# A change to a kernel

A Trainium2 kernel in raw Bass. Each change is traced through the code before it is run; then its result is given, and at the end why.

## The inputs

The reference program's inputs, by name, type and shape:

~~~text
x: float32 [8, 256, 256]
ctx_1024: float32 [8, 77, 256]
L0_xattn_Wq: float32 [256, 256]
L0_xattn_Wk: float32 [256, 256]
L0_xattn_Wv: float32 [256, 256]
L0_xattn_gate: float32 [1, 16, 1, 1]
L0_xattn_ln_g: float32 [256]
L0_xattn_ln_b: float32 [256]
L0_xattn_Wp: float32 [256, 256]
L0_xattn_bp: float32 [256]
L0_ffn_ln1_weight: float32 [256]
L0_ffn_ln1_bias: float32 [256]
L0_ffn_ln2_weight: float32 [256]
L0_ffn_ln2_bias: float32 [256]
L0_ffn_qkv_weight: float32 [384, 256]
L0_ffn_proj_weight: float32 [256, 256]
L0_ffn_router_weight: float32 [16, 256]
L0_ffn_moe_w1: float32 [16, 512, 256]
L0_ffn_moe_w2: float32 [16, 256, 512]
~~~

## The kernel

This version passes the check below. Parts that the changes do not touch are left out, as marked.

~~~python
from contextlib import ExitStack
import numpy as np
import concourse.bass as bass
import concourse.mybir as mybir
F32 = mybir.dt.float32
F16 = mybir.dt.float16
BF16 = mybir.dt.bfloat16
U32 = mybir.dt.uint32
ALU = mybir.AluOpType
ACT = mybir.ActivationFunctionType
AX = mybir.AxisListType
P = 128
B, N, DIM = 8, 256, 256
HALVES = N // P
CTX = 77
H, HD = 16, 16
KV_H = 4
REP = H // KV_H
# ... lines 19 to 21 left out
NT = B * N // P
E, TOP, FFN = 16, 2, 512
CAP = -(-B * N * TOP * 5 // (E * 4))
TRASH = E * CAP
EPS = 1e-5
SCALE = HD ** -0.5
QKV = (H + 2 * KV_H) * HD
PAIRS = H // 2
GROUP = 8
PARTS = 4
STACK = PARTS * HD
ROWS = STACK + 2
VW = HD + 1
# ... lines 35 to 41 left out
def wait(eng, semaphore, value):
    if not isinstance(value, int) or value > 0:
        eng.wait_ge(semaphore, value)
def hold(eng, held, semaphore, value):
    eng.wait_ge(semaphore, value)
    eng.sem_inc(held, 1)
class Own:
    def __init__(self, eng, semaphore, base):
        self.eng, self.semaphore, self.base, self.n = eng, semaphore, base, 0
    def step(self, instruction):
        instruction.then_inc(self.semaphore, 1)
        self.n += 1
    def settle(self):
        self.eng.wait_ge(self.semaphore, self.base + self.n)
def heads(ap):
    return ap.rearrange("p (h d) -> p h d", d=HD)
def cross_attention(nc, sb, sem, s):
    ps = s.ps
    xn = sb("xn", [P, HALVES, DIM])
# ... lines 61 to 63 left out
    qs = [sb(f"qs{i}", [ROWS, H, N], F16) for i in range(2)]
    ks = [sb(f"ks{i}", [ROWS, H, KEYS], F16) for i in range(2)]
    vh = [sb(f"vh{i}", [P, 3, H, VW], F16) for i in range(2)]
    vl = [sb(f"vl{i}", [P, 3, H, VW], F16) for i in range(2)]
    v0f = sb("v0f", [CTX, DIM])
    tv0 = [sb(f"tv0{i}", [P, DIM]) for i in range(2)]
    nmx = sb("nmx", [P, HALVES, H], F16)
# ... lines 71 to 74 left out
    rs = sb("rs", [P, HALVES, H])
    o32 = sb("o32", [P, HALVES, DIM])
    ob = sb("ob", [P, HALVES, DIM], BF16)
    z = sb("z", [P, HALVES, DIM])
# ... lines 79 to 101 left out
    with nc.Block() as block:
        @block.sync
        def _(sp):
            s.stacks = list(zip(qs, ks))
            s.load_constants(sp)
            def stack(dst, src, g, rows):
                for r in rows:
                    sp.dma_start(dst[r * HD:(r + 1) * HD, g * GROUP:(g + 1) * GROUP, :],
                                 src[:, g, :]).then_inc(stacked, 16)
# ... lines 111 to 144 left out
        def _(pool):
# ... lines 146 to 159 left out
            def add_bias(b):
                pool.wait_ge(xn_done, b + 1)
                for t in range(HALVES):
                    i = pool.tensor_tensor(s.x1[:, HALVES * b + t, :], s.x1[:, HALVES * b + t, :],
                                           s.bp_sb[:], ALU.add)
                i.then_inc(bias_added, 1)
            def hi(b, p):
# ... lines 167 to 170 left out
                pool.tensor_scalar(ph[p % 2][:, 0:2, :], pf[p % 2][:, 0:2, :], 1.0, 0.0, ALU.mult,
                                   ALU.add).then_inc(p_hi, 1)
                hold(pool, held_pool, exped, 3 * t + 3)
                pool.tensor_scalar(ph[p % 2][0:CTX_SOFT, 2, :], pf[p % 2][0:CTX_SOFT, 2, :], 1.0, 0.0,
                                   ALU.mult, ALU.add).then_inc(p_hi, 1)
                pool.wait_ge(p_hi, 2 * t + 2)
                pool.tensor_tensor(pl[p % 2][0:CTX_SOFT, 2, :], pf[p % 2][0:CTX_SOFT, 2, :],
                                   ph[p % 2][0:CTX_SOFT, 2, :], ALU.subtract).then_inc(ctx_lo, 1)
# ... lines 179 to 199 left out
        def _(pe):
            def transposes(src, bank):
                for f in range(2):
                    for t in range(HALVES):
                        i = pe.transpose(ps[:, bank, f * N + t * P:f * N + (t + 1) * P],
                                         src[:, t, f * P:(f + 1) * P], s.id32[:])
# ... lines 206 to 229 left out
            def project_v(a, c):
# ... lines 231 to 234 left out
                for n in range(2):
                    for f in range(2):
                        i = pe.matmul(ps[:, 7, n * DIM:(n + 1) * DIM], xct[:, f, n * P:(n + 1) * P],
                                      s.wv_sb[:, f, :], start=f == 0, stop=f == 1)
                i.then_inc(v_ps, 1)
            def project_ctx_v(a):
                pe.wait_ge(v_lo, 2 * a + 1)
                for f in range(2):
                    i = pe.matmul(ps[0:CTX, 7, 0:DIM], xct[:, f, N:KEYS], s.wv_sb[:, f, :],
                                  start=f == 0, stop=f == 1)
                i.then_inc(v_ps, 1)
            def spread_v0(a):
                pe.wait_ge(v0_done, a + 1)
                pe.wait_ge(v_lo, 2 * a + 2)
                pe.matmul(ps[:, 7, 0:DIM], s.ctx0_sb[:], v0f[:], start=True, stop=True).then_inc(v0_ps, 1)
# ... lines 250 to 288 left out
            def values(b, par, p, e):
# ... lines 290 to 296 left out
                for q in range(HALVES):
                    n = 0
                    for left, right in ((ph, vh), (ph, vl), (pl, vh)):
                        for c in range(3):
                            k = P if c < 2 else CTX_SOFT
                            slab, at = (e, c * N) if c < 2 else (2, e * N)
                            i = pe.matmul(ps[:, 5 + q, h * VW:(h + 1) * VW],
                                          left[p % 2][0:k, slab, at + q * P:at + (q + 1) * P],
                                          right[par][0:k, c, h, :], start=n == 0, stop=n == 8)
# ... lines 306 to 315 left out
            def project_out(c):
                pe.wait_ge(zt_done, 2 * c + 2)
                for t in range(HALVES):
                    for f in range(2):
                        i = pe.matmul(ps[:, 7, t * DIM:(t + 1) * DIM], zt[:, f, t * P:(t + 1) * P],
# ... lines 321 to 336 left out
            def iteration(b, a, c, par):
                odd = 1 - par
                for p in range(PAIRS):
# ... lines 340 to 347 left out
                    def value(e):
                        if p == 0 and c is not None:
                            values(c, odd, PAIRS - 1, e)
                        elif p > 0 and b is not None:
                            values(b, par, p - 1, e)
# ... lines 353 to 406 left out
        def _(act):
            def copy(dst, src):
                return act.activation(dst, src, ACT.Copy)
# ... lines 410 to 420 left out
            def split_v(a, par):
                act.wait_ge(v_ps, 2 * a + 1)
                copy(vh[par][:, 0:2, :, 0:HD],
                     ps[:, 7, :].rearrange("p (c h d) -> p c h d", c=2, h=H)).then_inc(v_hi, 1)
            def split_ctx_v(a, par):
                act.wait_ge(v_ps, 2 * a + 2)
                copy(v0f[:], ps[0:CTX, 7, 0:DIM]).then_inc(v0_done, 1)
                copy(vh[par][0:CTX, 2, :, 0:HD], heads(ps[0:CTX, 7, 0:DIM])).then_inc(v_hi, 1)
# ... lines 429 to 432 left out
            def exponentials(b, p):
                t = PAIRS * b + p
                if not (isinstance(b, int) and t < 2):
                    act.wait_ge(p_lo, t - 1)
                    act.wait_ge(ctx_lo, t - 1)
                for e in range(2):
                    act.wait_ge(scores, 3 * t + e + 1)
                    act.activation(pf[p % 2][:, e, :], ps[:, e, :], ACT.Exp, scale=SCALE).then_inc(exped, 1)
                act.wait_ge(scores, 3 * t + 3)
                act.activation(pf[p % 2][0:CTX_SOFT, 2, :], ps[0:CTX_SOFT, 2, :], ACT.Exp,
                               scale=SCALE).then_inc(exped, 1)
            def affine(dst, gain, bias, done):
                for f in range(2):
                    act.activation(dst[:, f, :], ps[:, 7, f * N:(f + 1) * N], ACT.Identity,
                                   bias=bias[:, f:f + 1], scale=gain[:, f:f + 1]).then_inc(done, 1)
# ... lines 448 to 458 left out
            def store_qkv(c, t):
                act.wait_ge(qkv_ps, 2 * c + t + 1)
                copy(s.qkv[:, HALVES * c + t, :], ps[:, 7, 0:QKV]).then_inc(qkv_done, 1)
            def iteration(b, a, c, par):
                odd = 1 - par
                for p in range(PAIRS):
# ... lines 465 to 473 left out
                    if b is not None:
                        exponentials(b, p)
# ... lines 476 to 494 left out
            copy(s.id16[:], s.id32[:]).then_inc(s.id16_done, 1)
# ... lines 496 to 505 left out
        def _(dve):
            C_STEPS = 15
            def moments(own, src, bn, mv, ve, ready):
                for t in range(HALVES):
                    own.step(dve.bn_stats(bn[:, t, :], src(t)))
                hold(dve, held_dve, own.semaphore, own.base + own.n)
                for t in range(HALVES):
                    own.step(dve.bn_aggr(mv[:, t, :], bn[:, t, :]))
                own.settle()
                dve.tensor_scalar(ve[:], mv[:, :, 1], EPS, None, ALU.add).then_inc(ready, 1)
            def center(dst, src, mv, rstd):
                for t in range(HALVES):
                    i = dve.tensor_scalar(dst(t), src(t), mv[:, t, 0:1], rstd[:, t:t + 1], ALU.subtract,
                                          ALU.mult)
# ... lines 520 to 524 left out
            def norm_x(own, first, last):
                for t in range(first, last):
                    own.step(dve.bn_stats(bn_a[:, t, :], s.x1[:, t, :]))
                own.settle()
                for t in range(first, last):
                    own.step(dve.bn_aggr(mv_a[:, t, :], bn_a[:, t, :]))
                own.settle()
                dve.tensor_scalar(ve_a[:, first:last], mv_a[:, first:last, 1], EPS, None,
                                  ALU.add).then_inc(var_a, 1)
            def center_x(a):
                for t in range(HALVES):
                    n = HALVES * a + t
                    i = dve.tensor_scalar(xn[:, t, :], s.x1[:, n, :], mv_a[:, n, 0:1], rstd_a[:, n, :],
                                          ALU.subtract, ALU.mult)
                i.then_inc(xn_done, 1)
            def split_q(a):
                dve.wait_ge(q_hi, a + 1)
                dve.tensor_tensor(ql[:], ps[:, 7, :].rearrange("p (g n) -> p g n", g=2), qh[:],
                                  ALU.subtract).then_inc(q_lo, 1)
            def split_k(a, g):
                dve.wait_ge(k_hi, 2 * a + g + 1)
                dve.tensor_tensor(kl[:, g, :], ps[:, 7, 0:KEYS], kh[:, g, :],
                                  ALU.subtract).then_inc(k_lo, 1)
            def split_v(a, par):
                dve.wait_ge(v_hi, 2 * a + 1)
                dve.tensor_tensor(vl[par][:, 0:2, :, 0:HD],
                                  ps[:, 7, :].rearrange("p (c h d) -> p c h d", c=2, h=H),
                                  vh[par][:, 0:2, :, 0:HD], ALU.subtract).then_inc(v_lo, 1)
            def split_ctx_v(a, par):
                dve.wait_ge(v_hi, 2 * a + 2)
                dve.tensor_tensor(vl[par][0:CTX, 2, :, 0:HD], heads(ps[0:CTX, 7, 0:DIM]),
                                  vh[par][0:CTX, 2, :, 0:HD], ALU.subtract).then_inc(v_lo, 1)
            def gate_v0(a, par):
                dve.wait_ge(v0_ps, a + 1)
                dve.tensor_tensor(heads(tv0[par][:]), heads(ps[:, 7, 0:DIM]),
                                  s.tgate[:].unsqueeze(2).to_broadcast([P, H, HD]),
                                  ALU.mult).then_inc(tv0_done, 1)
            def max_unit(a, u):
                p, t = u // HALVES, u % HALVES
                dve.wait_ge(max_ps, UNITS * a + u + 1)
                dve.tensor_reduce(nmx[:, t, 2 * p:2 * p + 2], ps[:, 3:5, 0:SOFT], AX.X, ALU.max,
                                  negate=True).then_inc(max_done, 1)
            def lo(b, p):
                t = PAIRS * b + p
                dve.wait_ge(p_hi, 2 * t + 1)
                dve.tensor_tensor(pl[p % 2][:, 0:2, :], pf[p % 2][:, 0:2, :], ph[p % 2][:, 0:2, :],
                                  ALU.subtract).then_inc(p_lo, 1)
            def attended(own, c, par):
                dve.wait_ge(pv, PAIRS * c + PAIRS)
                out = ps[:, 5:7, 0:H * VW].rearrange("p q (h w) -> p q h w", w=VW)
                own.step(dve.reciprocal(rs[:], out[:, :, :, HD]))
                own.settle()
                for t in range(HALVES):
                    i = dve.tensor_tensor(heads(o32[:, t, :]), out[:, t, :, 0:HD],
                                          rs[:, t, :].unsqueeze(2).to_broadcast([P, H, HD]), ALU.mult)
                i.then_inc(pv_read, 1)
                dve.wait_ge(pv_read, c + 1)
                own.step(dve.tensor_tensor(ob[:], o32[:], tv0[par][:].unsqueeze(1).to_broadcast(
                    [P, HALVES, DIM]), ALU.add))
# ... lines 584 to 588 left out
            def residual(own, c):
                dve.wait_ge(wp_ps, c + 1)
                dve.wait_ge(bias_added, c + 1)
                for t in range(HALVES):
                    i = dve.tensor_tensor(s.x1[:, HALVES * c + t, :], ps[:, 7, t * DIM:(t + 1) * DIM],
                                          s.x1[:, HALVES * c + t, :], ALU.add)
                i.then_inc(wp_read, 1)
                hold(dve, held_dve, wp_read, c + 1)
                moments(own, rows(s.x1, c), bn_c, mv_c, ve_c, var_c)
            def second_norm(own, c):
                dve.wait_ge(rstd_c_done, 3 * c + 2)
                own.step(center(rows(s.hid, c), rows(s.x1, c), mv_c, rstd_c))
                hold(dve, held_dve, own_c, own.base + own.n)
                moments(own, rows(s.hid, c), bn_c, mv_c, ve_c, var_c)
            def center_second(c):
                dve.wait_ge(rstd_c_done, 3 * c + 3)
                center(part(z), rows(s.hid, c), mv_c, rstd_c).then_inc(y_done, 1)
# ... lines 606 to 650 left out
                        if p == 5:
                            center_second(c)
                    unit()
                    assert not units
                if own is not None:
                    assert own.n == C_STEPS, own.n
            own = Own(dve, own_a, 0)
            dve.wait_ge(s.x_in[0], 16)
            norm_x(own, 0, HALVES)
            dve.wait_ge(s.x_in[1], 16)
            norm_x(own, HALVES, NT)
            dve.wait_ge(rstd_a_done, 1)
            iteration(None, 0, None, 1)
            dve.wait_ge(rstd_a_done, 2)
            iteration(0, 1, None, 0)
            with dve.Fori(0, (B - 2) // 2) as i:
                for odd in (0, 1):
                    n = 2 * i + 1 + odd
                    iteration(n, n + 1, n - 1, 1 - odd)
            iteration(B - 1, None, B - 2, 1)
# ... lines 671 to 714 stand in the diff
            for half in range(HALVES):
# ... lines 716 to 837 stand in the diff
                    for f in range(2):
# ... lines 839 to 856 stand in the diff
    probs = sb("probs", [P, NT, E])
    best = sb("best", [P, NT, 8])
    which = sb("which", [P, NT, 8], U32)
    whichf = sb("whichf", [P, NT, TOP])
    hot = [sb(f"hot{k}", [P, NT, E]) for k in range(TOP)]
    both = sb("both", [P, NT, E])
    earlier = sb("earlier", [P, NT, E])
    place = sb("place", [P, NT, E])
    tmp = [sb(f"tmp_e{k}", [P, NT, E]) for k in range(2)]
    at, base, keep, row = ([sb(f"{n}{k}", [P, NT]) for k in range(TOP)] for n in ("at", "base", "keep", "row"))
    shifted, exp_done, both_done, counted = sem("shifted_e"), sem("exp_done_e"), sem("both_done"), sem("counted")
    own_e = sem("own_e")
    def over_experts(ap):
        return ap[:].unsqueeze(2).to_broadcast([P, NT, E])
    def over_tiles(ap):
        return ap[:].unsqueeze(1).to_broadcast([P, NT, E])
    with nc.Block() as block:
        @block.scalar
        def _(act):
            act.wait_ge(shifted, 1)
            act.activation(probs[:], probs[:], ACT.Exp).then_inc(exp_done, 1)
        @block.tensor
        def _(pe):
            pe.wait_ge(both_done, 1)
            pe.matmul(ps[:, 5, 0:NT * E], s.before_sb[:, 0, :], both[:].rearrange("p t e -> p (t e)"),
                      start=True, stop=True).then_inc(counted, 1)
            pe.matmul(ps[:, 6, 0:NT * E], s.before_sb[:, 1, :], both[:].rearrange("p t e -> p (t e)"),
                      start=True, stop=True).then_inc(counted, 1)
        @block.vector
        def _(dve):
            own = Own(dve, own_e, 0)
            def do(*instructions):
                for i in instructions:
                    own.step(i)
                own.settle()
            def tiles(bank):
                return ps[:, bank, 0:NT * E].rearrange("p (t e) -> p t e", e=E)
            do(dve.tensor_reduce(mx[:], tiles(4), AX.X, ALU.max))
            dve.tensor_tensor(probs[:], tiles(4), over_experts(mx), ALU.subtract).then_inc(shifted, 1)
            dve.wait_ge(exp_done, 1)
            do(dve.tensor_reduce(tot[:], probs[:], AX.X, ALU.add))
            do(dve.reciprocal(inv[:], tot[:]))
            do(dve.tensor_tensor(probs[:], probs[:], over_experts(inv), ALU.mult))
            do(*(dve.max(best[:, t, :], probs[:, t, :]) for t in range(NT)))
            do(*(dve.max_index(which[:, t, :], best[:, t, :], probs[:, t, :]) for t in range(NT)))
            do(dve.tensor_copy(whichf[:], which[:, :, 0:TOP]))
            do(*(dve.tensor_tensor(hot[k][:], over_tiles(s.experts_sb), over_experts(whichf[:, :, k]),
                                   ALU.is_equal) for k in range(TOP)))
            dve.tensor_tensor(both[:], hot[0][:], hot[1][:], ALU.add).then_inc(both_done, 1)
            do(dve.memset(earlier[:, 0, :], 0.0))
            dve.wait_ge(counted, 2)
            for t in range(1, NT):
                do(dve.tensor_tensor(earlier[:, t, :], tiles(6)[:, t - 1, :], earlier[:, t - 1, :], ALU.add))
            do(dve.tensor_tensor(place[:], tiles(5), earlier[:], ALU.add))
            for k in range(TOP):
                do(dve.tensor_tensor(tmp[0][:], hot[k][:], place[:], ALU.mult),
                   dve.tensor_tensor(tmp[1][:], hot[k][:], over_tiles(s.base_sb), ALU.mult))
                do(dve.tensor_reduce(at[k][:], tmp[0][:], AX.X, ALU.add),
                   dve.tensor_reduce(base[k][:], tmp[1][:], AX.X, ALU.add))
                do(dve.tensor_scalar(keep[k][:], at[k][:], float(CAP), None, ALU.is_lt))
                do(dve.tensor_tensor(s.gates[k][:], best[:, :, k], keep[k][:], ALU.mult),
                   dve.tensor_tensor(row[k][:], base[k][:], at[k][:], ALU.add),
                   dve.tensor_scalar(at[k][:], at[k][:], float(CAP - 1), None, ALU.min))
                do(dve.tensor_tensor(row[k][:], row[k][:], s.trash_sb[:, k, :], ALU.subtract),
                   dve.tensor_tensor(at[k][:], at[k][:], base[k][:], ALU.add))
                do(dve.tensor_tensor(row[k][:], row[k][:], keep[k][:], ALU.mult),
                   dve.tensor_copy(s.read_rows[k][:], at[k][:]))
                do(dve.tensor_tensor(row[k][:], row[k][:], s.trash_sb[:, k, :], ALU.add))
                do(dve.tensor_copy(s.write_rows[k][:], row[k][:]))
def run_experts(nc, sb, sem, s):
    ps = s.ps
    w1r = [sb(f"w1r{i}", [P, 2, FFN]) for i in range(2)]
    w2r = [sb(f"w2r{i}", [P, FFN // P, DIM]) for i in range(2)]
    xr = [sb(f"xr{i}", [P, len(EXPERT_TILES), DIM]) for i in range(2)]
# ... lines 931 to 937 stand in the diff
    weights_in = [sem("weights_in0"), sem("weights_in1")]
    rows_in = [sem("rows_in0"), sem("rows_in1")]
    y_out = [sem("y_out0"), sem("y_out1")]
# ... lines 941 to 947 stand in the diff
    with nc.Block() as block:
        @block.sync
        def _(sp):
            def load_weights(e, par):
                sp.dma_start(w1r[par][:], s.w1[e].rearrange("(f p) n -> p f n", p=P)).then_inc(weights_in[par], 16)
                sp.dma_start(w2r[par][:], s.w2[e].rearrange("(f p) n -> p f n", p=P)).then_inc(weights_in[par], 16)
            def load_rows(e, par):
                full = s.slots_dram[0:E * CAP].rearrange("(e r) d -> e r d", e=E)[e]
                sp.dma_start(xr[par][:, 0:LAST, :], full[0:FULL].rearrange("(t p) d -> p t d", p=P)).then_inc(rows_in[par], 16)
                sp.dma_start(xr[par][0:CAP - FULL, LAST, :], full[FULL:CAP]).then_inc(rows_in[par], 16)
            def store(e, par):
                sp.wait_ge(y_done, LAST * e + e + LAST + 1)
                full = s.ffn_dram.rearrange("(e r) d -> e r d", e=E)[e]
                sp.dma_start(full[0:FULL].rearrange("(t p) d -> p t d", p=P), y[par][:, 0:LAST, :]).then_inc(y_out[par], 16)
                sp.dma_start(full[FULL:CAP], y[par][0:CAP - FULL, LAST, :]).then_inc(y_out[par], 16)
            for n in range(2):
                load_weights(n, n)
            sp.wait_ge(scattered, 16 * TOP * NT)
            sp.wait_ge(zeroed, 16 * s.N_ZERO)
            for n in range(2):
                load_rows(n, n)
            with sp.Fori(0, (E - 2) // 2) as i:
                for par in (0, 1):
                    e = 2 * i + par
                    sp.wait_ge(xt_ps, e + 1)
                    load_rows(e + 2, par)
                    store(e, par)
                    load_weights(e + 2, par)
            for e in (E - 2, E - 1):
                store(e, e % 2)
            for par in (0, 1):
                sp.wait_ge(y_out[par], 32 * E // 2)
            sp.sem_inc(ys_done, 1)
            for t in range(NT):
                sp.wait_ge(weighed, t + 1)
                sp.dma_start(s.out_rows[t], s.x1[:, t, :]).then_inc(out_done, 16)
            sp.wait_ge(out_done, 16 * NT)
        @block.gpsimd
        def _(pool):
            pool.wait_ge(zeroed, 16 * s.N_ZERO)
            for t in range(NT):
                for k in range(TOP):
# ... lines 990 to 1004 stand in the diff
                pe.wait_ge(rows_in[par], 32 * (e // 2 + 1) if isinstance(e, int) else 16 * (e - par) + 32)
                wait(pe, xt_done, 2 * e)
                for f in range(2):
                    for n, (at, m) in enumerate(EXPERT_TILES):
                        i = pe.transpose(ps[:, f, at:at + m], xr[par][0:m, n, f * P:(f + 1) * P],
                                         s.id32[0:m, 0:m])
                i.then_inc(xt_ps, 1)
            def up(e, par):
                pe.wait_ge(weights_in[par], 32 * (e // 2 + 1) if isinstance(e, int) else 16 * (e - par) + 32)
                pe.wait_ge(xt_done, 2 * e + 2)
                for j in range(F):
                    if not (isinstance(e, int) and e == 0 and j < 2):
                        pe.wait_ge(up_done, F * e + j - 1)
                    for f in range(2):
                        i = pe.matmul(ps[:, 2 + j % 2, 0:CAP], w1r[par][:, f, j * P:(j + 1) * P],
                                      xt[par][:, f, :], start=f == 0, stop=f == 1)
                    i.then_inc(up_ps, 1)
            def down(e, par):
                pe.wait_ge(up_done, F * e + F)
                for n, (at, m) in enumerate(EXPERT_TILES):
                    wait(pe, y_done, len(EXPERT_TILES) * (e - 1) + n + 1)
                    for j in range(F):
                        i = pe.matmul(ps[0:m, 4 + n, 0:DIM], act_t[par][:, j, at:at + m], w2r[par][:, j, :],
# ... lines 1028 to 1037 left out
            with pe.Fori(1, E // 2 - 1) as i:
                for par in (0, 1):
                    expert(2 * i + par, par)
            expert(E - 2, 0)
            expert(E - 1, 1, last=True)
        @block.scalar
        def _(act):
# ... lines 1045 to 1049 left out
            with act.Fori(0, E // 2) as i:
# ... lines 1051 to 1053 left out
        def _(dve):
            def copy_xt(e, par):
                dve.wait_ge(xt_ps, e + 1)
                for f in range(2):
                    dve.tensor_copy(xt[par][:, f, :], ps[:, f, 0:CAP]).then_inc(xt_done, 1)
            def copy_y(e, par):
                wait(dve, y_out[par], 32 * (e // 2) if isinstance(e, int) else 16 * (e - par))
                for n, (at, m) in enumerate(EXPERT_TILES):
                    dve.wait_ge(down_ps, len(EXPERT_TILES) * e + n + 1)
                    dve.tensor_copy(y[par][0:m, n, :], ps[0:m, 4 + n, 0:DIM]).then_inc(y_done, 1)
            def expert(e, par, last=False):
                if not last:
                    copy_xt(e + 1, 1 - par)
                copy_y(e, par)
            copy_xt(0, 0)
            expert(0, 0)
            expert(1, 1)
            with dve.Fori(1, E // 2 - 1) as i:
                for par in (0, 1):
                    expert(2 * i + par, par)
# ... lines 1074 to 1085 stand in the diff
                   trash_rows, stack_rows, out):
    with ExitStack() as whole:
        s = Shared()
        def allocator(stack):
            def sb(name, shape, dt=F32):
                return stack.enter_context(nc.sbuf_tensor(name, shape, dt))
            return sb
        def sem(name):
            return whole.enter_context(nc.semaphore(name))
        sb = allocator(whole)
        s.ps = whole.enter_context(nc.psum_tensor("ps", [P, 8, 512], F32))
        s.slots_dram = nc.dram_tensor("expert_slots", (TRASH + TOP * NT * P, DIM), F32).ap()
        s.ffn_dram = nc.dram_tensor("expert_results", (E * CAP, DIM), F32).ap()
        s.w1, s.w2 = w1, w2
        s.out_rows = out.rearrange("b (h p) d -> (b h) p d", p=P)
        s.x1 = sb("x1", [P, NT, DIM])
        s.hid = sb("hid", [P, NT, DIM])
        s.id32 = sb("id32", [P, P])
        s.minus_half = sb("minus_half", [P, NT])
        s.wproj_sb = sb("wproj_sb", [P, 2, DIM])
        s.wr_sb = sb("wr_sb", [P, 2, E])
        s.w2n_sb, s.b2n_sb = sb("w2n_sb", [P, DIM]), sb("b2n_sb", [P, DIM])
        s.before_sb = sb("before_sb", [P, 2, P])
        s.experts_sb, s.base_sb = sb("experts_sb", [P, E]), sb("base_sb", [P, E])
        s.trash_sb = sb("trash_sb", [P, TOP, NT])
        s.gates = [sb(f"gates{k}", [P, NT]) for k in range(TOP)]
        s.read_rows = [sb(f"read_rows{k}", [P, NT], U32) for k in range(TOP)]
        s.write_rows = [sb(f"write_rows{k}", [P, NT], U32) for k in range(TOP)]
# ... lines 1114 to 1118 left out
        s.qkv = sb("qkv", [P, NT, QKV])
        with ExitStack() as first:
            sb = allocator(first)
            s.zeros = sb("zeros", [P, 4 * DIM])
            s.id16 = sb("id16", [P, P], F16)
            s.wq_sb, s.wk_sb, s.wv_sb, s.wp_sb = (
                sb(n, [P, 2, DIM]) for n in ("wq_sb", "wk_sb", "wv_sb", "wp_sb"))
            s.wqkv_sb = sb("wqkv_sb", [P, 2, QKV])
            s.g_sb, s.b_sb, s.g1_sb, s.b1_sb = (sb(n, [P, 2]) for n in ("g_sb", "b_sb", "g1_sb", "b1_sb"))
            s.bp_sb = sb("bp_sb", [P, DIM])
            s.gate_sb, s.tgate = sb("gate_sb", [P, H]), sb("tgate", [P, H])
            s.ctx0_sb = sb("ctx0_sb", [CTX, P])
            s.ctx_sb = sb("ctx_sb", [P, B, 2, CTX])
            first_ones = [(s.id32, ident), (s.wq_sb, wq), (s.ctx_sb, ctx_t)]
# ... lines 1133 to 1136 left out
            late = [(s.wproj_sb, wproj), (s.wr_sb, wrouter), (s.w2n_sb, ln2_w.partition_broadcast(P)),
                    (s.b2n_sb, ln2_b.partition_broadcast(P)), (s.before_sb, before),
# ... lines 1139 to 1143 left out
            s.N_ZERO = E * CAP // (4 * P)
            def load_constants(sp):
                sp.dma_start(s.x1[:, 0:2, :], x_tiles[:, 0:2, :]).then_inc(s.x_in[0], 16)
                for dst, src in first_ones:
                    sp.dma_start(dst[:], src).then_inc(s.first_in, 16)
                sp.dma_start(s.x1[:, 2:NT, :], x_tiles[:, 2:NT, :]).then_inc(s.x_in[1], 16)
                for dst, src in early:
                    sp.dma_start(dst[:], src).then_inc(s.const_in, 16)
# ... lines 1152 to 1154 left out
                for dst, src in late:
                    sp.dma_start(dst[:], src).then_inc(s.late_in, 16)
            def clear_slots(sp):
                view = s.slots_dram[0:E * CAP].rearrange("(n p r) d -> n p (r d)", p=P, r=4)
# ... lines 1159 to 1164 left out
        s.ln2 = whole.enter_context(nc.sbuf_tensor("ln2", [P, NT, DIM], F32))
# ... lines 1166 to 1174 left out
def kernel(**inputs):
# ... lines 1176 to 1180 left out
    def by_head_dim(w):
        return w.reshape(DIM, 2, GROUP, HD).transpose(0, 1, 3, 2).reshape(DIM, DIM)
# ... lines 1183 to 1187 left out
    before = np.stack([np.triu(np.ones((P, P), np.float32), 1), np.ones((P, P), np.float32)], axis=1)
    trash = (TRASH + np.arange(TOP * NT * P, dtype=np.float32).reshape(TOP, NT, P)).transpose(2, 0, 1)
    arrays = {
# ... lines 1191 to 1195 left out
        "gate": a["L0_xattn_gate"].reshape(H),
# ... lines 1197 to 1212 left out
        "experts": np.arange(E, dtype=np.float32),
        "expert_base": np.arange(E, dtype=np.float32) * CAP,
        "trash_rows": trash,
        "stack_rows": np.repeat(np.array([0, 1, 1], np.float16), H * KEYS).reshape(3, H, KEYS),
# ... lines 1217 to 1219 left out
    for name in _INS:
        array = np.ascontiguousarray(arrays[name])
        feeds[f"in_{name}"] = array
        args.append(nc.dram_tensor(f"in_{name}", array.shape, mybir.dt.from_np(array.dtype),
                                   kind="ExternalInput").ap())
    args.append(nc.dram_tensor("out", (B, N, DIM), F32, kind="ExternalOutput").ap())
# ... lines 1226 to 1228 left out
~~~

## The check

Each version is built for the chip and then run in the instruction-level simulator with its race detector on. The run must end, and the outputs must be finite and agree with the reference within bounds. A version can fail by a data race, a semaphore race, a deadlock, NaN or inf, wrong values, a read of memory that it has not written, or a refusal by the build. The simulator fills memory that was never written with NaN and refuses most reads of bytes that still belong to an earlier tile.

## Change 1, to the kernel above

~~~diff
--- before.py
+++ after.py
@@ -671,44 +671,49 @@
             iteration(None, None, B - 1, 0)
 def second_attention(nc, sb, sem, s):
     ps = s.ps
-    prod = [sb(f"prod{i}", [P, B, DIM]) for i in range(2)]
+    RING = 4
+    prod = [sb(f"prod{i}", [P, B, DIM]) for i in range(RING)]
     sc = [sb(f"sc{i}", [P, B, B, H]) for i in range(HALVES)]
     red = [sb(f"red{i}", [P, B, H]) for i in range(HALVES)]
     inv = [sb(f"inv{i}", [P, B, H]) for i in range(HALVES)]
     ao = [sb(f"ao{i}", [P, B, DIM]) for i in range(HALVES)]
     aot = [sb(f"aot{i}", [P, 2, P]) for i in range(2)]
-    bn = sb("bn_d", [P, B, 6])
+    ln2t = [sb(f"ln2t{i}", [P, 2, P]) for i in range(2)]
+    bn = [sb(f"bn_d{i}", [P, B, 6]) for i in range(HALVES)]
     mv = [sb(f"mv_d{i}", [P, B, 2]) for i in range(HALVES)]
     ve = [sb(f"ve_d{i}", [P, B]) for i in range(HALVES)]
     rstd = [sb(f"rstd_d{i}", [P, B]) for i in range(HALVES)]
-    centered = [sb(f"centered{i}", [P, DIM]) for i in range(2)]
+    scaled = [sb(f"scaled{i}", [P, DIM]) for i in range(3)]
     masked = sem("masked")
     prod_pool, prod_dve, prod_read = sem("prod_pool"), sem("prod_dve"), sem("prod_read")
     shifted, exp_done, weighted = sem("shifted"), sem("exp_done"), sem("weighted")
-    ao_done, ao_ps, aot_done, proj_ps, hid_done = sem("ao_done"), sem("ao_ps"), sem("aot_done"), sem("proj_ps"), sem("hid_done")
-    var_d, rstd_done, centered_done, ln2_done = sem("var_d"), sem("rstd_d_done"), sem("centered_done"), sem("ln2_done")
+    ao_ps, aot_done, proj_ps, hid_done = sem("ao_ps"), sem("aot_done"), sem("proj_ps"), sem("hid_done")
+    var_d, rstd_done, ln2_done = sem("var_d"), sem("rstd_d_done"), sem("ln2_done")
     ln2_ps, ln2t_done, logits_ps = sem("ln2_ps"), sem("ln2t_done"), sem("logits_ps")
-    own_d = sem("own_d")
-    own_pool = sem("own_pool_d")
-    ROUNDS = 2 * B
+    own_d, scaled_done = sem("own_d"), sem("scaled_done")
+    ROUNDS = 2 * HALVES * B
     POOL_KV = 3
-    def score_product(eng, half, k, g, dst):
-        n = B - k
-        q = s.qkv[:, half::HALVES, g * REP * HD:(g + 1) * REP * HD][:, k:B, :]
-        key = s.qkv[:, HALVES * k + half, H * HD + g * HD:H * HD + (g + 1) * HD]
-        return eng.tensor_tensor(
-            dst[:, 0:n, g * REP * HD:(g + 1) * REP * HD].rearrange("p q (r d) -> p q r d", d=HD),
-            q.rearrange("p q (r d) -> p q r d", d=HD),
-            key.unsqueeze(1).unsqueeze(1).to_broadcast([P, n, REP, HD]), ALU.mult)
-    def value_product(eng, half, q, g, dst):
-        n = q + 1
-        at = (H + KV_H) * HD + g * HD
-        v = s.qkv[:, half::HALVES, at:at + HD][:, 0:n, :]
-        w = sc[half][:, q, 0:n, g * REP:(g + 1) * REP]
-        return eng.tensor_tensor(
-            dst[:, 0:n, g * REP * HD:(g + 1) * REP * HD].rearrange("p k (r d) -> p k r d", d=HD),
-            w.unsqueeze(3).to_broadcast([P, n, REP, HD]),
-            v.unsqueeze(2).to_broadcast([P, n, REP, HD]), ALU.mult)
+    def product(eng, n, g):
+        values, half, r = n // (HALVES * B), n // B % HALVES, n % B
+        dst = prod[n % RING]
+        over = slice(g * REP * HD, (g + 1) * REP * HD)
+        if values:
+            at = (H + KV_H) * HD + g * HD
+            left = sc[half][:, r, 0:r + 1, g * REP:(g + 1) * REP].unsqueeze(3).to_broadcast([P, r + 1, REP, HD])
+            right = s.qkv[:, half::HALVES, at:at + HD][:, 0:r + 1, :].unsqueeze(2).to_broadcast([P, r + 1, REP, HD])
+            m = r + 1
+        else:
+            m = B - r
+            key = s.qkv[:, HALVES * r + half, H * HD + g * HD:H * HD + (g + 1) * HD]
+            left = s.qkv[:, half::HALVES, over][:, r:B, :].rearrange("p q (r d) -> p q r d", d=HD)
+            right = key.unsqueeze(1).unsqueeze(1).to_broadcast([P, m, REP, HD])
+        return eng.tensor_tensor(dst[:, 0:m, over].rearrange("p q (r d) -> p q r d", d=HD), left, right, ALU.mult)
+    TILES = [("project", n) for n in range(B + 1)]
+    for k in range(B):
+        TILES.append(("logits", k))
+        if k + 1 < B:
+            TILES.append(("project", B + 1 + k))
+    TILES += [("logits", B + k) for k in range(B)]
     with nc.Block() as block:
         @block.gpsimd
         def _(pool):
@@ -716,122 +721,150 @@
                 for q in range(B - 1):
                     i = pool.memset(sc[half][:, q, q + 1:B, :], MASKED)
                 i.then_inc(masked, 1)
-            for half in range(HALVES):
-                for r in range(ROUNDS):
-                    n = ROUNDS * half + r
-                    if n >= 2:
-                        pool.wait_ge(prod_read, n - 1)
-                    if r == B:
-                        pool.wait_ge(weighted, half + 1)
-                    for g in range(KV_H - POOL_KV, KV_H):
-                        i = (score_product if r < B else value_product)(pool, half, r % B, g, prod[n % 2])
-                    i.then_inc(prod_pool, 1)
+            for n in range(ROUNDS):
+                if n >= RING:
+                    pool.wait_ge(prod_read, n - RING + 1)
+                if n >= HALVES * B and n % B == 0:
+                    pool.wait_ge(weighted, n // B - 1)
+                for g in range(KV_H - POOL_KV, KV_H):
+                    i = product(pool, n, g)
+                i.then_inc(prod_pool, 1)
             for half in range(HALVES):
                 pool.wait_ge(var_d, half + 1)
                 pool.tensor_tensor(rstd[half][:], ve[half][:], s.minus_half[:, 0:B],
                                    ALU.pow).then_inc(rstd_done, 1)
-                for k in range(B):
-                    t, n = HALVES * k + half, B * half + k
-                    pool.tensor_tensor(s.x1[:, t, :], s.x1[:, t, :], s.hid[:, t, :], ALU.add)
-                    pool.wait_ge(centered_done, n + 1)
-                    pool.tensor_tensor(centered[n % 2][:], centered[n % 2][:], s.w2n_sb[:],
-                                       ALU.mult).then_inc(own_pool, 1)
-                    pool.wait_ge(own_pool, n + 1)
-                    pool.tensor_tensor(s.ln2[:, t, :], centered[n % 2][:], s.b2n_sb[:],
-                                       ALU.add).then_inc(ln2_done, 1)
         @block.vector
         def _(dve):
             own = Own(dve, own_d, 0)
-            def round_(half, r):
-                n = ROUNDS * half + r
+            def products(n):
+                if n >= HALVES * B and n % B == 0:
+                    dve.wait_ge(weighted, n // B - 1)
                 for g in range(KV_H - POOL_KV):
-                    i = (score_product if r < B else value_product)(dve, half, r % B, g, prod[n % 2])
+                    i = product(dve, n, g)
                 i.then_inc(prod_dve, 1)
+            def reduce(n):
+                values, half, r = n // (HALVES * B), n // B % HALVES, n % B
                 dve.wait_ge(prod_dve, n + 1)
                 dve.wait_ge(prod_pool, n + 1)
-                if r < B:
-                    q = B - r
-                    dve.tensor_reduce(sc[half][:, r:B, r, :],
-                                      prod[n % 2][:, 0:q, :].rearrange("p q (h d) -> p q h d", d=HD),
+                if values:
+                    dve.tensor_reduce(ao[half][:, r, :], prod[n % RING][:, 0:r + 1, :].rearrange("p k x -> p x k"),
                                       AX.X, ALU.add).then_inc(prod_read, 1)
                 else:
-                    q = r - B
-                    dve.tensor_reduce(ao[half][:, q, :],
-                                      prod[n % 2][:, 0:q + 1, :].rearrange("p k x -> p x k"),
+                    dve.tensor_reduce(sc[half][:, r:B, r, :],
+                                      prod[n % RING][:, 0:B - r, :].rearrange("p q (h d) -> p q h d", d=HD),
                                       AX.X, ALU.add).then_inc(prod_read, 1)
-            def softmax(half):
-                by_key = sc[half][:].rearrange("p q k h -> p q h k")
-                dve.wait_ge(prod_read, ROUNDS * half + B)
-                own.step(dve.tensor_reduce(red[half][:], by_key, AX.X, ALU.max))
+            def by_key(half):
+                return sc[half][:].rearrange("p q k h -> p q h k")
+            def shift(half):
+                dve.wait_ge(masked, half + 1)
+                dve.wait_ge(prod_read, B * half + B)
+                own.step(dve.tensor_reduce(red[half][:], by_key(half), AX.X, ALU.max))
                 own.settle()
                 dve.tensor_tensor(sc[half][:], sc[half][:], red[half][:].unsqueeze(2).to_broadcast(
                     [P, B, B, H]), ALU.subtract).then_inc(shifted, 1)
+            def weigh(half):
                 dve.wait_ge(exp_done, half + 1)
-                own.step(dve.tensor_reduce(red[half][:], by_key, AX.X, ALU.add))
+                own.step(dve.tensor_reduce(red[half][:], by_key(half), AX.X, ALU.add))
                 own.settle()
                 own.step(dve.reciprocal(inv[half][:], red[half][:]))
                 own.settle()
                 dve.tensor_tensor(sc[half][:], sc[half][:], inv[half][:].unsqueeze(2).to_broadcast(
                     [P, B, B, H]), ALU.mult).then_inc(weighted, 1)
-                dve.wait_ge(weighted, half + 1)
-            def hidden(half):
-                for k in range(B):
-                    t, n = HALVES * k + half, B * half + k
-                    dve.wait_ge(proj_ps, n + 1)
-                    dve.tensor_tensor(s.hid[:, t, :], ps[:, 2 + n % 2, 0:DIM], s.hid[:, t, :],
-                                      ALU.add).then_inc(hid_done, 1)
-                    dve.wait_ge(hid_done, n + 1)
-                    own.step(dve.bn_stats(bn[:, k, :], s.hid[:, t, :]))
+            def hidden(n):
+                half, k = n // B, n % B
+                t = HALVES * k + half
+                dve.wait_ge(proj_ps, n + 1)
+                dve.tensor_tensor(s.hid[:, t, :], ps[:, 2 + n % 2, 0:DIM], s.hid[:, t, :],
+                                  ALU.add).then_inc(hid_done, 1)
+            def stats(n):
+                half, k = n // B, n % B
+                dve.wait_ge(hid_done, n + 1)
+                own.step(dve.bn_stats(bn[half][:, k, :], s.hid[:, HALVES * k + half, :]))
+            def variance(half):
                 own.settle()
                 for k in range(B):
-                    own.step(dve.bn_aggr(mv[half][:, k, :], bn[:, k, :]))
+                    own.step(dve.bn_aggr(mv[half][:, k, :], bn[half][:, k, :]))
                 own.settle()
                 dve.tensor_scalar(ve[half][:], mv[half][:, :, 1], EPS, None, ALU.add).then_inc(var_d, 1)
-                dve.wait_ge(rstd_done, half + 1)
-                for k in range(B):
-                    t, n = HALVES * k + half, B * half + k
-                    if n >= 2:
-                        dve.wait_ge(ln2_done, n - 1)
-                    dve.tensor_scalar(centered[n % 2][:], s.hid[:, t, :], mv[half][:, k, 0:1],
-                                      rstd[half][:, k:k + 1], ALU.subtract,
-                                      ALU.mult).then_inc(centered_done, 1)
-            for half in range(HALVES):
-                dve.wait_ge(masked, half + 1)
-                for r in range(B):
-                    round_(half, r)
-                softmax(half)
-                for r in range(B, ROUNDS):
-                    round_(half, r)
-            for half in range(HALVES):
-                hidden(half)
+            def scale(n):
+                half, k = n // B, n % B
+                if n >= 3:
+                    dve.wait_ge(ln2_done, n - 2)
+                dve.scalar_tensor_tensor(scaled[n % 3][:], s.hid[:, HALVES * k + half, :], mv[half][:, k, 0:1],
+                                         s.w2n_sb[:], ALU.subtract, ALU.mult).then_inc(scaled_done, 1)
+            def norm(n):
+                half, k = n // B, n % B
+                if k == 0:
+                    dve.wait_ge(rstd_done, half + 1)
+                dve.wait_ge(scaled_done, n + 1)
+                dve.scalar_tensor_tensor(s.ln2[:, HALVES * k + half, :], scaled[n % 3][:],
+                                         rstd[half][:, k:k + 1], s.b2n_sb[:], ALU.mult,
+                                         ALU.add).then_inc(ln2_done, 1)
+            products(0)
+            for n in range(ROUNDS):
+                if n + 1 < ROUNDS:
+                    products(n + 1)
+                reduce(n)
+                if n in (B - 1, 2 * B - 1):
+                    shift(n // B)
+                if n in (B + 1, 2 * B + 1):
+                    weigh(n // B - 1)
+                if n >= 3 * B:
+                    hidden(n - 3 * B)
+                    if n > 3 * B:
+                        stats(n - 3 * B - 1)
+            stats(B - 1)
+            variance(0)
+            scale(0)
+            for k in range(B):
+                if k + 1 < B:
+                    scale(k + 1)
+                norm(k)
+                hidden(B + k)
+                if k >= 1:
+                    stats(B + k - 1)
+            stats(2 * B - 1)
+            variance(1)
+            scale(B)
+            for k in range(B):
+                if k + 1 < B:
+                    scale(B + k + 1)
+                norm(B + k)
         @block.scalar
         def _(act):
-            for half in range(HALVES):
+            def exponentials(half):
                 act.wait_ge(shifted, half + 1)
                 act.activation(sc[half][:], sc[half][:], ACT.Exp, scale=SCALE).then_inc(exp_done, 1)
-            for half in range(HALVES):
-                for k in range(B):
-                    n = B * half + k
-                    act.wait_ge(ao_ps, n + 1)
-                    act.activation(aot[n % 2][:], ps[:, n % 2, 0:2 * P].rearrange("p (f t) -> p f t", f=2),
-                                   ACT.Copy).then_inc(aot_done, 1)
-            for n in range(NT):
-                act.wait_ge(ln2_ps, n + 1)
-                act.activation(aot[n % 2][:], ps[:, n % 2, 0:2 * P].rearrange("p (f t) -> p f t", f=2),
-                               ACT.Copy).then_inc(ln2t_done, 1)
+            def evacuate(what, n):
+                src, dst, ready, done = {"project": (0, aot, ao_ps, aot_done),
+                                         "logits": (6, ln2t, ln2_ps, ln2t_done)}[what]
+                act.wait_ge(ready, n + 1)
+                act.activation(dst[n % 2][:], ps[:, src + n % 2, 0:2 * P].rearrange("p (f t) -> p f t", f=2),
+                               ACT.Copy).then_inc(done, 1)
+            exponentials(0)
+            exponentials(1)
+            for what, n in TILES:
+                evacuate(what, n)
         @block.tensor
         def _(pe):
-            def transpose_tile(src, n):
+            def transpose_tile(src, bank):
                 for f in range(2):
-                    i = pe.transpose(ps[:, n % 2, f * P:(f + 1) * P], src[:, f * P:(f + 1) * P], s.id32[:])
+                    i = pe.transpose(ps[:, bank, f * P:(f + 1) * P], src[:, f * P:(f + 1) * P], s.id32[:])
                 return i
-            for half in range(HALVES):
-                for k in range(B):
-                    n = B * half + k
-                    pe.wait_ge(prod_read, ROUNDS * half + B + k + 1)
+            def transposed(what, n):
+                half, k = n // B, n % B
+                if what == "project":
+                    pe.wait_ge(prod_read, (HALVES + half) * B + k + 1)
                     if n >= 2:
                         pe.wait_ge(aot_done, n - 1)
-                    transpose_tile(ao[half][:, k, :], n).then_inc(ao_ps, 1)
+                    transpose_tile(ao[half][:, k, :], n % 2).then_inc(ao_ps, 1)
+                else:
+                    pe.wait_ge(ln2_done, n + 1)
+                    if n >= 2:
+                        pe.wait_ge(ln2t_done, n - 1)
+                    transpose_tile(s.ln2[:, HALVES * k + half, :], 6 + n % 2).then_inc(ln2_ps, 1)
+            def multiplied(what, n):
+                if what == "project":
                     pe.wait_ge(aot_done, n + 1)
                     if n >= 2:
                         pe.wait_ge(hid_done, n - 1)
@@ -839,18 +872,18 @@
                         i = pe.matmul(ps[:, 2 + n % 2, 0:DIM], aot[n % 2][:, f, :], s.wproj_sb[:, f, :],
                                       start=f == 0, stop=f == 1)
                     i.then_inc(proj_ps, 1)
-            for half in range(HALVES):
-                for k in range(B):
-                    t, n = HALVES * k + half, B * half + k
-                    pe.wait_ge(ln2_done, n + 1)
-                    if n >= 2:
-                        pe.wait_ge(ln2t_done, n - 1)
-                    transpose_tile(s.ln2[:, t, :], n).then_inc(ln2_ps, 1)
+                else:
+                    t = HALVES * (n % B) + n // B
                     pe.wait_ge(ln2t_done, n + 1)
                     for f in range(2):
-                        i = pe.matmul(ps[:, 4, t * E:(t + 1) * E], aot[n % 2][:, f, :], s.wr_sb[:, f, :],
+                        i = pe.matmul(ps[:, 4, t * E:(t + 1) * E], ln2t[n % 2][:, f, :], s.wr_sb[:, f, :],
                                       start=f == 0, stop=f == 1)
                     i.then_inc(logits_ps, 1)
+            for i, tile in enumerate(TILES):
+                transposed(*tile)
+                if i > 0:
+                    multiplied(*TILES[i - 1])
+            multiplied(*TILES[-1])
 def route(nc, sb, sem, s):
     ps = s.ps
     mx, tot, inv = (sb(n, [P, NT]) for n in ("mx_e", "tot_e", "inv_e"))
@@ -931,7 +964,8 @@
     xt = [sb(f"xt{i}", [P, 2, CAP]) for i in range(2)]
     act_t = [sb(f"act_t{i}", [P, FFN // P, CAP]) for i in range(2)]
     y = [sb(f"y{i}", [P, len(EXPERT_TILES), DIM]) for i in range(2)]
-    got = [[sb(f"got{k}{i}", [P, DIM]) for i in range(2)] for k in range(TOP)]
+    GOT = 6
+    got = [[sb(f"got{k}{i}", [P, DIM]) for i in range(GOT)] for k in range(TOP)]
     F = FFN // P
     FULL = CAP // P * P
     LAST = len(EXPERT_TILES) - 1
@@ -941,7 +975,8 @@
     zeroed, scattered = s.zeroed, sem("scattered")
     xt_ps, xt_done, up_ps, up_done, down_ps, y_done = (
         sem("xt_ps_f"), sem("xt_done_f"), sem("up_ps"), sem("up_done"), sem("down_ps"), sem("y_done_f"))
-    gathered = [sem("gathered0"), sem("gathered1")]
+    gathered = [sem(f"gathered{i}") for i in range(GOT)]
+    summed = sem("summed")
     weighed, out_done = sem("weighed"), sem("out_done")
     own_f = sem("own_f")
     ys_done = sem("ys_done")
@@ -990,15 +1025,17 @@
                     pool.indirect_dma_start(
                         s.slots_dram, bass.IndirectOffsetOnAxis(ap=s.write_rows[k][:, t:t + 1], axis=0),
                         s.ln2[:, t, :], None).then_inc(scattered, 16)
+            for t in range(NT):
+                pool.tensor_tensor(s.x1[:, t, :], s.x1[:, t, :], s.hid[:, t, :], ALU.add).then_inc(summed, 1)
             pool.wait_ge(ys_done, 1)
             for t in range(NT):
-                if t >= 2:
-                    pool.wait_ge(weighed, t - 1)
+                if t >= GOT:
+                    pool.wait_ge(weighed, t - GOT + 1)
                 for k in range(TOP):
                     pool.indirect_dma_start(
-                        got[k][t % 2][:], None, s.ffn_dram,
+                        got[k][t % GOT][:], None, s.ffn_dram,
                         bass.IndirectOffsetOnAxis(ap=s.read_rows[k][:, t:t + 1], axis=0)
-                    ).then_inc(gathered[t % 2], 16)
+                    ).then_inc(gathered[t % GOT], 16)
         @block.tensor
         def _(pe):
             def transposes(e, par):
@@ -1074,12 +1111,13 @@
             expert(E - 2, 0)
             expert(E - 1, 1, last=True)
             own = Own(dve, own_f, 0)
+            dve.wait_ge(summed, NT)
             for t in range(NT):
-                dve.wait_ge(gathered[t % 2], 16 * TOP * (t // 2 + 1))
-                own.step(dve.scalar_tensor_tensor(s.x1[:, t, :], got[0][t % 2][:], s.gates[0][:, t:t + 1],
+                dve.wait_ge(gathered[t % GOT], 16 * TOP * (t // GOT + 1))
+                own.step(dve.scalar_tensor_tensor(s.x1[:, t, :], got[0][t % GOT][:], s.gates[0][:, t:t + 1],
                                                   s.x1[:, t, :], ALU.mult, ALU.add))
                 own.settle()
-                dve.scalar_tensor_tensor(s.x1[:, t, :], got[1][t % 2][:], s.gates[1][:, t:t + 1],
+                dve.scalar_tensor_tensor(s.x1[:, t, :], got[1][t % GOT][:], s.gates[1][:, t:t + 1],
                                          s.x1[:, t, :], ALU.mult, ALU.add).then_inc(weighed, 1)
 def bass_xattn_moe(nc, x, ctx_t, wq, wk, wv, gate, ln_g, ln_b, wp, bp, ln1_w, ln1_b, ln2_w, ln2_b,
                    wqkv, wproj, wrouter, w1, w2, ident, before, ctx0_row, experts, expert_base,
~~~

### Trace

1. The diff in order.
 - Buffers: `prod` ring 2→4, `ln2t` added, `bn` doubled per half, `centered` replaced by `scaled` ×3. Semaphores: `ao_done`, `centered_done`, `own_pool` go, `scaled_done` comes. `ROUNDS` becomes 32.
 - `product(eng, n, g)` merges the two product functions; `TILES` lists 16 project and 16 logits entries.
 - Pool: one loop over 32 rounds; x1+hid and the normalisation multiplies are removed.
 - Vector: products one round ahead, shift/weigh split, hidden/stats/variance/scale/norm interleaved.
 - Scalar: both exponentials, then `evacuate` over `TILES`, banks 0/1 and 6/7.
 - Tensor: transposes one tile ahead of matmuls; logits still in bank 4.
 - Experts: `got` ring 2→6, six `gathered` semaphores, `summed`, x1+hid done on Pool, wait on `summed`.

2. Space. `prod` is 4·8·256·4 = 32 KiB per partition, formerly 16. `x1`, `hid`, `ln2` are 16 KiB each, `qkv` 16·384·4 = 24 KiB, `sc` 8, `ao` 16, `aot`+`ln2t` 4, `scaled` 3. That is 135 KiB plus small constants, far below the roughly 208 KiB the Trainium skill's SBUF page gives as usable. In the experts, `got` rises from 4 to 12 KiB in a scope of about 55 KiB. Room remains.

3. Round numbering. `n // 16` selects values, `n // 8 % 2` the half, `n % 8` r. n=0..7 scores half 0, 8..15 scores half 1, 16..23 values half 0, 24..31 values half 1. Shapes match the removed functions: scores `m = B - r` over q from r, values `r + 1` keys. Operand order to `tensor_tensor` is left·right; multiplication is indifferent to the swap.

4. Can Pool overwrite a `prod` slot still being read? Pool at n=4 waits `prod_read` ≥ 1, which is reduce(0), the reader of slot 0; at n=31 it waits 28, reduce(27), slot 3. Vector: `products(n+1)` comes before `reduce(n)`; its slot was read by reduce(n-3). The order is products(n-1), reduce(n-2), products(n), reduce(n-1), and reduce(n-3) precedes products(n-1), whose completion reduce(n-1) awaited through `prod_dve` ≥ n. The queue is strict FIFO, so that reader is finished. Vector writes columns of g=0, Pool g=1..3, so these do not overlap. Each reduce awaits both `prod_dve` and `prod_pool` ≥ n+1.

5. The early wait on `masked` has moved into `shift`. Does reduce(0) collide with the memsets? It writes `sc[0][:, 0:8, 0, :]`, k=0; the memsets write k ≥ q+1 in row q. In general reduce writes q ≥ k and the memsets k > q: disjoint. Moreover reduce(0) waits `prod_pool` ≥ 1, incremented by a Pool instruction after all memsets. `shift(half)`, the first reader of masked bytes, waits `masked` itself. Closed.

6. Softmax order. shift(0) follows reduce(7) with `prod_read` ≥ 8; weigh(0) follows reduce(9), index `9//8 - 1` = 0; shift(1) at n=15, weigh(1) at n=17. products(16) is issued during trip 15 and waits `weighted` ≥ 1: done at trip 9. products(24), trip 23, waits 2: done at trip 17. Pool has the same two waits. `weigh` overwrites `red` after `exp_done`, which follows `shifted`, the last read of `red`. No cycle: reduce(17) needs Pool round 17 only, and Pool blocks on `weighted` 2 first at 24.

7. Projections in the loop. Project k of half 0 waits `prod_read` ≥ 17+k, the count after reduce(16+k); half 1 waits 25+k. hidden(0) at trip 24 needs `proj_ps` 1; its matmul sits behind transposed(1), needing 18. hidden(7) at trip 31 needs project 7, behind transposed(8), needing 25, met at trip 24. Project 7 needs `hid_done` ≥ 6, hidden(5) at trip 29. No cycle.

8. The interleaved tail, where a deadlock is likeliest. `TILES` is project 0..8, logits 0, project 9, ..., logits 6, project 15, logits 7..15. hidden(8) needs the project-8 matmul, issued after transposed(logits 0), which waits `ln2_done` ≥ 1. Vector issues norm(0) before hidden(8). At k, hidden(8+k) needs logits k transposed, `ln2_done` ≥ k+1, and norm(k) precedes it. At k=7 project 15 stands behind logits 7, needing norm(7), also earlier. norm(0) waits `rstd_done` 1, which Pool gives after its 32 rounds and `var_d` 1; variance(0) is earlier on Vector. Scalar evacuates in the same order as the transposes are issued. The chain always advances.

9. `scaled` ring. scale(n) for n ≥ 3 waits `ln2_done` ≥ n-2, the completion of norm(n-3), the slot's last reader. scale(3) is issued at k=2, after norm(0) and norm(1); it needs 1. scale(15) needs 13 with norms 0..13 issued. norm waits `scaled_done` ≥ n+1, covering the same-engine read-after-write against which the Trainium skill's VectorE page warns. `mv` is settled before `tensor_scalar` in `variance`, `hid` by `stats`' wait. Algebra: (x−mean)·w·rstd+b, equal to before up to rounding.

10. Operands of the two new `scalar_tensor_tensor` forms: SBUF fp32, [P,1] scalars, all from partition 0; the argument order matches the call in the experts. `w2n_sb` and `b2n_sb` now have Vector as reader. Their load waits are among left-out lines; earlier printed lines read them here without a local wait from Pool, and `wproj_sb` from Tensor, so the late loads are settled before this block as far as is shown.

11. PSUM. Project transposes use bank n%2 after `aot_done` ≥ n-1; matmuls 2+n%2 after `hid_done` ≥ n-1; logits transposes 6+n%2 after `ln2t_done` ≥ n-1. Those counts name evacuation n-2. `aot[n%2]` is rewritten only after `ao_ps` ≥ n+1, and transposed(n) follows multiplied(n-2) on Tensor, where matmuls complete in program order. `ln2t` has the same spacing even in the consecutive logits 7..15. Logit groups in bank 4 open and close one at a time with disjoint columns, so the clearing of bits harms no open group.

12. Experts. Each Pool add increments `summed`; Vector waits 16 before touching `x1`. Neither Pool's earlier scatters nor Vector's experts use `x1`, and `hid` is in the outer stack. Pool reaches the adds before waiting `ys_done`, so no cycle arises. Gather t=6 waits `weighed` ≥ 1, t=15 waits 10, releasing slots 0 and 3. The wait for t=15 is 32·(15//6+1) = 96, three pairs of 16. A next pair on a slot is issued only after the previous wait passed, so no early increment can fill the count.

13. Weighing. No race, cycle or shape fault was found. The riskiest access is hidden(8+k) behind logits transposes in the tail, closed by `norm(k)` standing before `hidden(B + k)`; the next is the fourfold ring, closed by `pool.wait_ge(prod_read, n - RING + 1)`. The forecast is a pass, with residual risk in unseen lines.

Verdict before the run: it passes the check (chance of passing: 88 in 100).

### Result

The version passed the check.

## Why change 1 passed

A near version failed with a data race:

~~~text
RaceCondition: Single-core race (core 0)
WRITE(scaled0) without proper synchronization with prior op READ(scaled0) which is DVE instruction #649, but this WRITE is only synchronized with DVE instructions through #647.
[cut]
~~~

From that version to this one:

~~~diff
--- before.py
+++ after.py
@@ -684,5 +684,5 @@
     ve = [sb(f"ve_d{i}", [P, B]) for i in range(HALVES)]
     rstd = [sb(f"rstd_d{i}", [P, B]) for i in range(HALVES)]
-    scaled = [sb(f"scaled{i}", [P, DIM]) for i in range(2)]
+    scaled = [sb(f"scaled{i}", [P, DIM]) for i in range(3)]
     masked = sem("masked")
     prod_pool, prod_dve, prod_read = sem("prod_pool"), sem("prod_dve"), sem("prod_read")
@@ -789,5 +789,7 @@
             def scale(n):
                 half, k = n // B, n % B
-                dve.scalar_tensor_tensor(scaled[n % 2][:], s.hid[:, HALVES * k + half, :], mv[half][:, k, 0:1],
+                if n >= 3:
+                    dve.wait_ge(ln2_done, n - 2)
+                dve.scalar_tensor_tensor(scaled[n % 3][:], s.hid[:, HALVES * k + half, :], mv[half][:, k, 0:1],
                                          s.w2n_sb[:], ALU.subtract, ALU.mult).then_inc(scaled_done, 1)
             def norm(n):
@@ -796,5 +798,5 @@
                     dve.wait_ge(rstd_done, half + 1)
                 dve.wait_ge(scaled_done, n + 1)
-                dve.scalar_tensor_tensor(s.ln2[:, HALVES * k + half, :], scaled[n % 2][:],
+                dve.scalar_tensor_tensor(s.ln2[:, HALVES * k + half, :], scaled[n % 3][:],
                                          rstd[half][:, k:k + 1], s.b2n_sb[:], ALU.mult,
                                          ALU.add).then_inc(ln2_done, 1)
~~~

The easiest place to break was reuse of a `scaled` slot by Vector itself. In the near version `scale(n)` wrote `scaled[n % 2]`, last read by `norm(n - 2)`, with no wait of its own.

In the first half `hidden(B + k)` happened to cover this. It waits `proj_ps`, and the project matmul stands on Tensor behind logits k, which waits `ln2_done` ≥ k+1. The last loop has no `hidden`. There the order is scale(8), scale(9), norm(8), scale(10), and the latest Vector instruction that norm(8) waited for is scale(8). That fits the message: the likely pair is norm(8) as #649, read of `scaled0`, and scale(10) as the write, with scale(8) as #647. The message does not name the calls.

Now `scaled[n % 3]` makes norm(n-3) the last reader, and `dve.wait_ge(ln2_done, n - 2)` waits for exactly that norm. For scale(10) that is 8, norm(7), on `scaled1`. norm(n-3) is always issued before scale(n), so the wait cannot lock.

The deciding rule, that queue order alone does not order a Vector write after an earlier Vector read, comes from the message. The Trainium skill gives Vector's queue as strict FIFO on its PSUM page, and its VectorE page reports stale data between instructions only for read-after-write; harm from this write-after-read on a chip is not run.

The trace in hindsight. The forecast was right. Step 9 decided it: it found the slot's last reader, norm(n-3), and the wait `ln2_done` ≥ n-2 that covers it; scale(3) needs 1 and scale(15) needs 13, both recounted. No step that bears on the result is false; step 3 speaks of an operand swap, but the diff keeps the operand order of both products. Step 10 rested on left-out load waits for `w2n_sb` and `b2n_sb`, inferred from older readers; the pass settles that doubt for the simulator. The pass also settles step 8's tail for deadlock. Step 13 ranked that tail and the `prod` ring as riskiest, while the near version broke at the `scaled` ring.

To carry over. When a multiply moves onto the engine that also refills its ring, check each refill for a semaphore wait covering the slot's last read, and trace every loop that refills it, since an unrelated wait may cover one loop and be absent from the next.
